# A change to a kernel

A Trainium2 kernel in raw Bass. Each change is traced through the code before it is run; then its result is given, and at the end why.

## The inputs

From the reference program:

~~~python
kernel_name = 'mk_recurrent_d1_jaxref_r8_281d79'
~~~

The reference program's inputs, by name, type and shape:

~~~text
L0_attn_x: float32 [16, 256, 128]
L0_attn_Wq: float32 [128, 128]
L0_attn_Aq: float32 [128, 8]
L0_attn_Bq: float32 [8, 128]
L0_attn_Wk: float32 [128, 128]
L0_attn_Ak: float32 [128, 8]
L0_attn_Bk: float32 [8, 128]
L0_attn_Wv: float32 [128, 128]
L0_attn_Av: float32 [128, 8]
L0_attn_Bv: float32 [8, 128]
L0_attn_Wp: float32 [128, 128]
L0_ffn_W1: float32 [8, 128, 512]
L0_ffn_b1: float32 [8, 512]
L0_ffn_W2: float32 [8, 512, 128]
L0_ffn_b2: float32 [8, 128]
L0_ffn_Wr: float32 [128, 8]
L0_ffn_br: float32 [8]
~~~

## The kernel

This version passes the check below. Parts that the changes do not touch are left out, as marked.

~~~python
from contextlib import ExitStack
import numpy as np
import concourse.bass as bass
import concourse.mybir as mybir
F32 = mybir.dt.float32
BF16 = mybir.dt.bfloat16
I32 = mybir.dt.int32
U32 = mybir.dt.uint32
ALU = mybir.AluOpType
ACT = mybir.ActivationFunctionType
AX = mybir.AxisListType
P = 128
NB, T, D = 16, 256, 128
NT = NB * T // P
H, DH = 16, 8
NP = H // 2
BLK = 64
NBLK = T // BLK
RANK = 8
LORA_SCALE = 16 / RANK
E, HID = 8, 512
VL = BLK
NC_H = HID // P
W2, NB1, CROW = HID, HID + NC_H * D, HID + NC_H * D + NC_H
WB = CROW + D
SLOT_TILES = (NB * T + E * (P - 1)) // P
# ... lines 27 to 38 stand in the diff
NX = len(XT)
XT_OF = {b: m for m, (b0, b1) in enumerate(XT) for b in range(b0, b1)}
NORM_VEC, NORM_ACT = (0, 1), (2, 4, 5)
NORM_POOL = tuple(n for n in range(NT) if n not in NORM_VEC + NORM_ACT)
UNITS = ([(3, (p, p + 1)) for p in range(0, NP, 2)] + [(2, (p, p + 1)) for p in range(0, NP, 2)]
         + [(1, tuple(range(p, p + 4))) for p in (0, 4)] + [(0, tuple(range(NP)))])
NU = len(UNITS)
# ... lines 46 to 52 left out
AHEAD = 4
TURN_O, PROJECT, TURN_MAX, TURN_BACK, VALUES_OF, OUT = 1, 1, 2, 3, 3, 4
# ... lines 55 to 57 left out
TILES_AT = {place: tuple(t for t, at in enumerate(PLACES) if at == place) for place in PLACES}
QUADS = (SLOT_TILES + 3) // 4
# ... lines 60 to 68 stand in the diff
CHUNK = 4
CHUNKS = NT // CHUNK
# ... lines 71 to 76 left out
def bank_uses():
# ... lines 78 to 92 left out
    for i in range(NB):
        for g, units in enumerate(GROUPS):
# ... lines 95 to 122 left out
            if (i, g) in TURN_AT:
                act.append(("rows", TURN_AT[i, g]))
# ... lines 125 to 128 left out
                    vec.append(("y", t - 1))
    vec.append(("o_tok", NB - 1))
# ... lines 131 to 142 stand in the diff
            return ctx.enter_context(nc.sbuf_tensor(name, shape, dt))
        def sem(name):
            return ctx.enter_context(nc.semaphore(name))
        banks = [ctx.enter_context(nc.psum_tensor(f"bank{i}", [P, 512], F32)) for i in range(8)]
        vec_bank, act_bank, pv_bank = banks[0:4], banks[4:7], banks[7]
# ... lines 148 to 156 left out
        ident_b = cb[:, 2 * BLK:2 * BLK + P]
        before_b = cb[:, 2 * BLK + P:2 * BLK + 2 * P]
        later_b = cb[:, 2 * BLK + 2 * P:2 * BLK + 2 * P + 2 * (NT + 1) * E].rearrange("p (h c) -> p h c", h=2)
        one_b = cb[:, 2 * BLK + 2 * P + 2 * (NT + 1) * E:2 * BLK + 2 * P + 2 * (NT + 1) * E + 1]
        dense = sb("dense", [P, 4 * P + E])
        w_raw = dense[:, 0:3 * P].rearrange("p (n d) -> p n d", n=3)
        wp_sb = dense[:, 3 * P:4 * P]
# ... lines 164 to 170 stand in the diff
        b1_sb = sb("b1_sb", [P, E, NC_H])
        b1_cols = sb("b1_cols", [P, E, NC_H, E])
        zeros = sb("zeros", [P, D])
        x_all = sb("x_all", [P, NT, D])
        xn_all = sb("xn_all", [P, NT, D])
        xnT_all = sb("xnT_all", [P, NB, T])
        s_all = xnT_all[:, :, :].rearrange("p b (j d) -> p (b j) d", d=D)
        stats = sb("stats", [P, NT, 6])
# ... lines 179 to 185 stand in the diff
        r32 = sb("r32", [P, 4, NT])
        r8 = sb("r8", [P, 8, E])
        r8i = sb("r8i", [P, 2, E], I32)
        slot_of = sb("slot_of", [P, NT], U32)
# ... lines 190 to 204 stand in the diff
        o2T = sb("o2T", [P, 2 * P])
        w_all = sb("w_all", [P, E, WB])
        w_slots = sb("w_slots", [P, 3, WB])
# ... lines 208 to 214 stand in the diff
        y_tok = xn_all
# ... lines 216 to 222 stand in the diff
            w_done xs_in0 xs_in1 y_out0 y_out1 y_out2
            gathered0 gathered1 gathered2 gathered3 gathered4 gathered5 gathered6 gathered7 tanh_done gate_done gated_done
            added added_vec last_done stored""".split()
        S = {n: sem(n) for n in names}
        vec_full, vec_empty = ([sem(f"vec_{n}{k}") for k in range(4)] for n in ("full", "empty"))
        act_full, act_empty = ([sem(f"act_{n}{k}") for k in range(3)] for n in ("full", "empty"))
        def wait(eng, name, value):
            if value > 0:
                eng.wait_ge(S[name], value)
# ... lines 232 to 234 left out
        def wait_vec_full(eng, *key):
            k, use = VEC[key]
            eng.wait_ge(vec_full[k], use + 1)
            return vec_bank[k], vec_empty[k]
        def wait_act_full(eng, *key):
            k, use = ACTS[key]
            eng.wait_ge(act_full[k], use + 1)
            return act_bank[k], act_empty[k]
        def wait_vec_emptied(eng, *key):
            k, use = VEC[key]
            eng.wait_ge(vec_empty[k], use + 1)
# ... lines 246 to 251 stand in the diff
            def load_x(c, n0, n1):
                sp.dma_start(x_all[:, n0:n1, :], x_tiles[:, n0:n1, :]).then_inc(S[f"x_in{c}"], 16)
            load_x(0, 0, 4)
            sp.dma_start(cf[:, :], const_f32).then_inc(S["ident_in"], 16)
            load_x(1, 4, 8)
            sp.dma_start(cb[:, :], const_bf16).then_inc(S["masks_in"], 16)
# ... lines 258 to 287 stand in the diff
            def load_rows(q):
                tiles = min(4, SLOT_TILES - 4 * q)
                if q == 0:
                    sp.wait_ge(S["scattered"], 16 * NT)
                if q >= 2:
                    k, use = ACTS["rows", q - 2]
                    sp.wait_ge(act_full[k], use + 1)
                sp.dma_start(xs_slot[:, q % 2, 0:tiles, :],
                             xs_dram[4 * q * P:(4 * q + tiles) * P].rearrange("(j p) d -> p j d", p=P)).then_inc(S[f"xs_in{q % 2}"], 16)
            def store_y(t):
                wait_vec_emptied(sp, "y", t)
                sp.dma_start(y_dram[t * P:(t + 1) * P, :], y_slot[:, t % 3, :]).then_inc(S[f"y_out{t % 3}"], 16)
            def store_out(c):
                if c < POOL_ADDS:
                    sp.wait_ge(S["added"], c + 1)
                else:
                    sp.wait_ge(S["added_vec"], c + 1 - POOL_ADDS)
                tiles = slice(CHUNK * c, CHUNK * (c + 1))
                sp.dma_start(out_tiles[:, tiles, :], y_tok[:, tiles, :]).then_inc(S["stored"], 16)
# ... lines 307 to 319 stand in the diff
                    if (i, g) in ROWS_AT:
                        load_rows(ROWS_AT[i, g])
# ... lines 322 to 329 left out
            sp.wait_ge(S["added_vec"], CHUNKS - POOL_ADDS)
            sp.dma_start(out_tiles[:, NT - 4:NT - 2, :], y_tok[:, NT - 4:NT - 2, :]).then_inc(S["stored"], 16)
            sp.wait_ge(S["last_done"], 1)
            sp.dma_start(out_tiles[:, NT - 2:NT, :], y_tok[:, NT - 2:NT, :]).then_inc(S["stored"], 16)
            sp.wait_ge(S["stored"], (CHUNKS + 1) * 16)
        @block.gpsimd
        def _(pool):
# ... lines 337 to 342 stand in the diff
            for r in range(2):
# ... lines 344 to 353 stand in the diff
                for n in range(n0, n1):
                    pool.indirect_dma_start(xs_dram[:, :], bass.IndirectOffsetOnAxis(slot_of[:, n:n + 1], axis=0),
                                            xn_all[:, n, :], None).then_inc(S["scattered"], 16)
            def gather(c):
                for n in range(CHUNK * c, CHUNK * (c + 1)):
                    pool.indirect_dma_start(y_tok[:, n, :], None, y_dram[:, :],
                                            bass.IndirectOffsetOnAxis(slot_of[:, n:n + 1], axis=0)).then_inc(S[f"gathered{c}"], 16)
# ... lines 361 to 376 left out
            third_part(4)
            for n in range(20, NT):
# ... lines 379 to 385 stand in the diff
            scatter(0, 6)
            third_part(6)
# ... lines 388 to 398 left out
            for c in range(CHUNKS):
                gather(c)
                if POOL_LAG <= c < POOL_LAG + POOL_ADDS:
# ... lines 402 to 415 stand in the diff
                act.activation(ln[:, 4, g], ln[:, 3, g], ACT.Sqrt).then_inc(S["std_done"], 1)
            def normalise(n):
                act.wait_ge(S["nmr_done"], 1 if n < 4 else 2)
                act.activation(xn_all[:, n, :], x_all[:, n, :], ACT.Identity, bias=nmr[:, n:n + 1], scale=rstd[:, n:n + 1]).then_inc(S["xn_act"], 1)
            def keep_xT(m):
                b0, b1 = XT[m]
# ... lines 422 to 436 stand in the diff
                for a in range(2):
                    half = slice(HALF * a, HALF * (a + 1))
                    last = act.activation(v_halves[b % 2][half, :, a, 0:DH], bank[half, 0:T].rearrange("p (c d) -> p c d", d=DH), ACT.Copy)
                    if a == 0:
                        last.then_inc(S["v_half_done"], 1)
# ... lines 442 to 473 stand in the diff
                if b > 0:
                    wait_act_full(act, "s", b - 1)
                act.activation(o2T[:, :], bank[:, 0:2 * P], ACT.Copy).then_inc(emptied, 1)
            def out_s(b):
                bank, emptied = wait_act_full(act, "s", b)
                act.activation(s_all[:, 2 * b:2 * b + 2, :], bank[:, 0:2 * D].rearrange("p (j d) -> p j d", d=D), ACT.Copy, scale=0.5).then_inc(emptied, 1)
            def gate_tanh(c):
                tiles = slice(CHUNK * c, CHUNK * (c + 1))
                act.wait_ge(S[f"gathered{c}"], 16 * CHUNK)
                wait(act, "gate_done", c - 1)
                act.activation(gate_e[c % 2], y_tok[:, tiles, :], ACT.Tanh, scale=0.5).then_inc(S["tanh_done"], 1)
            def turn_rows(q):
                bank, emptied = wait_act_full(act, "rows", q)
                tiles = min(4, SLOT_TILES - 4 * q)
                act.activation(xsT_slot[:, q % 2, 0:tiles, :].rearrange("p j k -> p (j k)"), bank[:, 0:tiles * P], ACT.Copy).then_inc(emptied, 1)
            def copy_weights(t):
# ... lines 490 to 492 left out
                act.activation(w_slot[t % 3], w_all[:, bass.ds(e, 1), :].rearrange("p o f -> p (o f)"), ACT.Copy).then_inc(S["w_done"], 1)
            def keep_o(b):
# ... lines 495 to 497 left out
                act.activation(oT[:, :], pv_bank[:, :], ACT.Copy).then_inc(S["oT_done"], 1)
            for i in range(NB):
                for g, units in enumerate(GROUPS):
                    for u in units:
                        n, pairs, ln_u = lens(u)
                        w, m = ln_u * len(pairs), i * NU + u
                        if m >= PROBS:
                            act.wait_ge(S["pv_ps"], (m - PROBS) // NU * NPV + BURST_OF[(m - PROBS) % NU] + 1)
                        bank, emptied = wait_act_full(act, "scores", i, u)
                        act.activation(probs[:, m % PROBS, 0:w], bank[:, 0:w], ACT.Exp).then_inc(emptied, 1)
# ... lines 508 to 543 left out
        def _(dve):
            seq = [0]
            def then(ins):
                seq[0] += 1
                ins.then_inc(S["dve_seq"], 1)
                dve.wait_ge(S["dve_seq"], seq[0])
            def moments(c, n0, n1):
# ... lines 551 to 557 stand in the diff
                dve.tensor_tensor(ln[:, 0, g], mean_e, mean_o, ALU.add)
                dve.tensor_tensor(ln[:, 1, g], mean_e, mean_o, ALU.subtract)
                then(dve.tensor_tensor(ln[:, 2, g], m2_e, m2_o, ALU.add))
                then(dve.tensor_tensor(ln[:, 1, g], ln[:, 1, g], ln[:, 1, g], ALU.mult))
                then(dve.tensor_scalar(ln[:, 2, g], ln[:, 2, g], 1.0 / D, EPS, ALU.mult, ALU.add))
                dve.scalar_tensor_tensor(ln[:, 3, g], ln[:, 1, g], 0.25, ln[:, 2, g], ALU.mult, ALU.add).then_inc(S["var_done"], 1)
# ... lines 564 to 569 left out
                dve.scalar_tensor_tensor(nmr[:, g], ln[:, 0, g], -0.5, rstd[:, g], ALU.mult, ALU.mult).then_inc(S["nmr_done"], 1)
# ... lines 571 to 573 left out
            def remainder(b):
                r = b % 2
                bank, emptied = wait_vec_full(dve, "qk", b)
# ... lines 577 to 583 stand in the diff
            dve.wait_ge(S["lora_ps"], 1)
            for n in range(3):
                dst = w_eff[:, n, :] if n < 2 else w_v[:, :, :]
                parts_of = (lambda a: a) if n < 2 else (lambda a: a.rearrange("p (a x) -> p a x", a=2))
                last = dve.scalar_tensor_tensor(dst, parts_of(pv_bank[:, n * P:(n + 1) * P]), LORA_SCALE, parts_of(w_raw[:, n, :]),
# ... lines 589 to 600 stand in the diff
                dve.tensor_reduce(row_max[b % 2][:, n, pairs[0]:pairs[-1] + 1],
                                  bank[:, 0:ln_u * len(pairs)].rearrange("p (c k) -> p c k", k=ln_u), AX.X, ALU.max).then_inc(emptied, 1)
            def max_parts(b, n):
                r = b % 2
                if n == 0:
                    for u in range(NU):
# ... lines 607 to 612 stand in the diff
                    dve.scalar_tensor_tensor(nmax_rem[:, :, :], row_max[r][:, :, :], -1.0, nmax[r][:, :, 0, :],
                                             ALU.mult, ALU.subtract).then_inc(S["nmax_r"], 1)
                if n == 2:
                    dve.wait_ge(S["nmax_r"], b + 1)
                    dve.tensor_copy(nmax[r][:, :, 1, :], nmax_rem[:, :, :]).then_inc(S["nmax2"], 1)
                if n == 3:
                    dve.wait_ge(S["nmax2"], b + 1)
                    dve.tensor_tensor(nmax[r][:, :, 2, :], nmax_rem[:, :, :], nmax[r][:, :, 1, :], ALU.subtract).then_inc(S["nmax3"], 1)
# ... lines 621 to 623 left out
            def keep_logits(m):
                b0, b1 = XT[m]
                tiles = slice(2 * b0, 2 * b1)
                bank, emptied = wait_vec_full(dve, "logits", m)
                if m == 0:
                    dve.wait_ge(S["biases_in"], 32)
                dve.tensor_tensor(logits[:, tiles, :], bank[:, 0:2 * (b1 - b0) * E].rearrange("p (n e) -> p n e", e=E),
                                  br_sb[:, :].unsqueeze(1).to_broadcast([P, 2 * (b1 - b0), E]), ALU.add).then_inc(emptied, 1)
            def choose():
# ... lines 633 to 638 left out
                dve.tensor_tensor(onehot_b[:, :, :], iota3, r32[:, 1, :].unsqueeze(2).to_broadcast(shape), ALU.is_equal).then_inc(S["onehot_done"], 1)
# ... lines 640 to 649 left out
            def token_slots():
                bank, emptied = wait_vec_full(dve, "rank")
                dve.tensor_tensor(m3[1], bank[:, 0:NT * E].rearrange("p (n e) -> p n e", e=E),
                                  r8[:, 4, :].unsqueeze(1).to_broadcast(shape), ALU.add).then_inc(emptied, 1)
# ... lines 654 to 664 left out
            def bias_columns():
                dve.wait_ge(S["biases_in"], 32)
                dve.tensor_scalar(w_all[:, :, NB1:CROW], b1_sb[:, :, :], -1.0, None, ALU.mult).then_inc(S["b1_done"], 1)
                then(dve.tensor_scalar(b1_cols[:, :, :, :], b1_sb[:, :, :].unsqueeze(3).to_broadcast([P, E, NC_H, E]), 0.0, None, ALU.max))
                flat = b1_cols[:, :, :, :].rearrange("p e c k -> p (e c k)")
# ... lines 670 to 681 stand in the diff
            for u in range(NU):
                unit_max(1, u)
            def divide(b, second):
                k, use = VEC["o_tok", b]
                ov = vec_bank[k][:, :].rearrange("p (c k) -> p c k", k=16)
                if not second:
                    dve.wait_ge(vec_full[k], use + 1)
                    dve.reciprocal(rz[:, :], ov[:, :, DH]).then_inc(S["rz_done"], 1)
                else:
# ... lines 691 to 693 left out
                    dve.tensor_tensor(o_tok[:, :, :].rearrange("p j (c d) -> p (j c) d", d=DH), ov[:, :, 0:DH],
                                      rz[:, :].unsqueeze(2).to_broadcast([P, 2 * H, DH]), ALU.mult).then_inc(vec_empty[k], 1)
            def relu(t):
# ... lines 697 to 699 left out
                dve.tensor_tensor(hT[:, t % 2], vec_bank[k][:, :].rearrange("p (c k) -> p c k", c=NC_H),
                                  w_slot[t % 3][:, NB1:CROW].unsqueeze(2).to_broadcast([P, NC_H, P]), ALU.max).then_inc(vec_empty[k], 1)
            def keep_y(t):
                bank, emptied = wait_vec_full(dve, "y", t)
                wait(dve, f"y_out{t % 3}", 16 * (t // 3))
                dve.tensor_tensor(y_slot[:, t % 3, :], bank[:, 0:D], w_slot[t % 3][:, CROW:WB], ALU.add).then_inc(emptied, 1)
            def crow_to_diag():
                bank, emptied = wait_vec_full(dve, "crow")
                dve.tensor_tensor(crow_diag, bank[0:E, 0:D].unsqueeze(1).to_broadcast([E, E, D]),
                                  ident_f[0:E, 0:E].unsqueeze(2).to_broadcast([E, E, D]), ALU.mult).then_inc(emptied, 1)
            def crow_keep(h):
                bank, emptied = wait_vec_full(dve, "crow", h)
                dve.tensor_copy(w_all[:, 4 * h:4 * h + 4, CROW:WB], bank[:, :].rearrange("p (e d) -> p e d", d=D)).then_inc(emptied, 1)
# ... lines 713 to 776 left out
        def _(pe):
# ... lines 778 to 787 left out
            pe.wait_ge(S["zero_src"], 1)
# ... lines 789 to 795 stand in the diff
                last = pe.matmul(pv_bank[:, n * P:(n + 1) * P], lora_b[:, n, :], lora_a[:, n, :], start=(n == 0), stop=True,
                                 skip_group_check=True)
# ... lines 798 to 802 left out
            def turn(m):
                b0, b1 = XT[m]
# ... lines 805 to 822 left out
            def route(m):
                b0, b1 = XT[m]
# ... lines 825 to 837 left out
            def rank():
                wait_act_emptied(pe, "counts")
                bank, full = begin_vec("rank")
                pe.matmul(bank[:, 0:NT * E], before_b, onehot_b[:, :, :].rearrange("p n e -> p (n e)"), start=True, stop=False,
                          skip_group_check=True)
                for h in range(2):
                    for c0, c1 in ((0, NT * E), (NT * E, (NT + 1) * E)):
# ... lines 845 to 855 stand in the diff
                for a in range(2):
                    rows, to = slice(HALF * a, HALF * (a + 1)), slice(HALF * (1 - a), HALF * (2 - a))
                    pe.matmul(bank[to, c * ln_u:(c + 1) * ln_u], q[rows, p, n * BLK:(n + 1) * BLK], k[rows, p, 0:(n + 1) * BLK],
                              start=(c == 0), stop=False, skip_group_check=True)
            def max_mask(u, bank, full):
                n, pairs, ln_u = lens(u)
                for a in range(2):
                    rows, to = slice(HALF * a, HALF * (a + 1)), slice(HALF * (1 - a), HALF * (2 - a))
                    last = pe.matmul(bank[to, 0:ln_u * len(pairs)].rearrange("p (c k) -> p c k", k=ln_u)[:, :, n * BLK:], ident_b[rows, rows],
                                     mask_qk[rows].unsqueeze(1).to_broadcast([HALF, len(pairs), BLK]), start=False, stop=True,
                                     skip_group_check=True)
                last.then_inc(full, 1)
            def scores_pair(b, u, c, bank):
# ... lines 869 to 871 left out
                for a in range(2):
                    rows = slice(HALF * a, HALF * (a + 1))
                    pe.matmul(bank[rows, c * ln_u:(c + 1) * ln_u], k[rows, p, kb * BLK:(kb + 1) * BLK], q[rows, p, kb * BLK:],
                              start=(c == 0), stop=False, skip_group_check=True)
            def scores_mask(u, bank, full):
                n, pairs, ln_u = lens(u)
                for a in range(2):
                    rows = slice(HALF * a, HALF * (a + 1))
                    last = pe.matmul(bank[rows, 0:ln_u * len(pairs)].rearrange("p (c k) -> p c k", k=ln_u)[:, :, 0:BLK], ident_b[rows, rows],
                                     mask_kq[rows].unsqueeze(1).to_broadcast([HALF, len(pairs), BLK]), start=False, stop=True,
                                     skip_group_check=True)
# ... lines 883 to 889 left out
                max_mask(u, bank, full)
# ... lines 891 to 897 stand in the diff
                if b + 2 < NB:
# ... lines 899 to 906 left out
            def values(b, burst):
                if burst == 0:
                    pe.wait_ge(S["v_half_done"], b + 1)
                    wait_act_emptied(pe, "v", b)
                    wait(pe, "oT_done", b)
                for w in BURSTS[burst]:
                    n, pairs, ln_u = lens(w)
                    kb = NBLK - 1 - n
                    wait_act_emptied(pe, "scores", b, w)
                    for c, p in enumerate(pairs):
                        j, half = p % 4, p // 4
                        last = pe.matmul(pv_bank[32 * j:32 * j + 32, half * T + kb * BLK:(half + 1) * T], v_diag[b % 2][:, kb, p, :],
                                         probs[:, (b * NU + w) % PROBS, c * ln_u:(c + 1) * ln_u], start=(kb == 0 and half == 0), stop=(kb == NBLK - 1),
                                         skip_group_check=True)
                last.then_inc(S["pv_ps"], 1)
# ... lines 922 to 931 stand in the diff
                bank, full = begin_vec("o_tok", b)
                for j in range(2):
                    for g in range(2):
                        last = pe.transpose(bank[:, (j * 2 + g) * P:(j * 2 + g + 1) * P], oT[:, g * T + j * P:g * T + (j + 1) * P], ident_f)
# ... lines 936 to 955 left out
            def hidden(t):
                pe.wait_ge(S["w_done"], t + 1)
                wait_act_emptied(pe, "rows", t // 4)
# ... lines 959 to 970 left out
            def constant_rows():
                pe.wait_ge(S["experts_in"], 16 * E)
                pe.wait_ge(S["b1_cols_done"], NC_H)
                bank, full = begin_vec("crow")
                for e in range(E):
                    for c in range(NC_H):
                        pe.matmul(bank[0:E, 0:D], b1_cols[:, e, c, :], w_all[:, e, W2 + c * D:W2 + (c + 1) * D], start=(e == 0 and c == 0), stop=False)
                pe.matmul(bank[0:E, 0:D], ones_f[0:E, 0:E], b2_sb, start=False, stop=True).then_inc(full, 1)
            def spread_rows(h):
                wait_vec_emptied(pe, "crow")
# ... lines 981 to 986 stand in the diff
            pe.wait_ge(S["w_eff_done"], 1)
# ... lines 988 to 990 left out
            project_v(0)
# ... lines 992 to 998 stand in the diff
                if u in (3, 5, 7):
                    route((u - 3) // 2)
            for u in range(NU):
# ... lines 1002 to 1048 left out
def shape_constants():
    def bf16_bits(a):
        u = np.asarray(a, np.float32).view(np.uint32)
        return ((u + 0x7fff + ((u >> 16) & 1)) >> 16).astype(np.uint16)
    def value(bits):
        return (bits.astype(np.uint32) << 16).view(np.float32)
    f = np.zeros((P, 2 * P + 64), np.float32)
    f[:, 0:P] = np.eye(P)
    f[:, P:2 * P] = 1.0
    f[:, 2 * P:2 * P + E] = np.arange(E) - E
    f[:, 2 * P + 8:2 * P + 8 + SLOT_TILES] = np.arange(SLOT_TILES)
    f[0:BLK, 2 * P + 50] = 1
    f[BLK:, 2 * P + 51] = 1
    i, j = np.arange(P)[:, None] % BLK, np.arange(BLK)[None, :]
    n, m = np.arange(P)[:, None], np.arange(P)[None, :]
    rows, columns = np.arange(NT * E)[:, None], np.arange((NT + 1) * E)[None, :]
    later = (rows % E == columns % E) & (rows // E < columns // E)
    later = later.reshape(2, P, (NT + 1) * E).transpose(1, 0, 2).reshape(P, 2 * (NT + 1) * E)
    b = np.concatenate([np.where(j > i, NEG, 0), np.where(j < i, NEG, 0), n == m, n < m, later, np.ones((P, 2))], axis=1)
    start = 2.0 ** (-2.0 ** (-(np.log2(H) - 3)))
    slope = np.array([start * start ** h for h in range(H)], np.float32).astype(np.float64)
    rise = slope.reshape(NP, 2).T[:, :, None] * np.arange(T)
    rise = rise.reshape(2, NP * T)
    cut, rest = [], rise
    for _ in range(3):
        cut.append(value(bf16_bits(rest)))
        rest = rest - cut[-1].astype(np.float64)
    q, k = np.zeros((2, 2, DH, NP * T)), np.zeros((2, 2, DH, NP * T))
# ... lines 1077 to 1085 stand in the diff
    from concourse.bass_utils import run_bass_kernel_spmd
    def pair_order(w):
        w = np.asarray(w)
        return w.reshape(w.shape[0], NP, 2, DH).transpose(0, 2, 3, 1).reshape(w.shape[0], H * DH)
    def halves(w):
        w = np.asarray(w)
# ... lines 1092 to 1098 stand in the diff
                                   np.asarray(L0_attn_Wp).T, np.asarray(L0_ffn_Wr)], axis=1),
# ... lines 1100 to 1107 stand in the diff
    args = [nc.dram_tensor(n, a.shape, mybir.dt.from_np(a.dtype), kind="ExternalInput").ap() for n, a in arrays.items()]
    out = nc.dram_tensor("out", (NB, T, D), F32, kind="ExternalOutput").ap()
    program(nc, *args, out)
    r = run_bass_kernel_spmd(nc, [arrays], core_ids=[0])
    return r.results[0]["out"]
~~~

## The check

Each version is built for the chip and then run in the instruction-level simulator with its race detector on. The run must end, and the outputs must be finite and agree with the reference within bounds. A version can fail by a data race, a semaphore race, a deadlock, NaN or inf, wrong values, a read of memory that it has not written, or a refusal by the build. The simulator fills memory that was never written with NaN and refuses most reads of bytes that still belong to an earlier tile.

## Change 1, to the kernel above

~~~diff
--- before.py
+++ after.py
@@ -27,12 +27,15 @@
 EPS = 1e-5
 LN_GROUPS = (slice(0, 4), slice(4, 8), slice(8, NT))
 NEG = -1e30
-PLACES_Q = ((0, 1, 2), (3, 5), (4,))
-PLACES_K = ((2, 3, 4), (0, 5), (1,))
-COPIES = [len(q) + len(k) for q, k in zip(PLACES_Q, PLACES_K)]
+PLACES_BOTH = ((2,), (5,), ())
+PLACES_Q = ((0, 1), (3,), (4,))
+PLACES_K = ((3, 4), (0,), (1,))
+COPIES = [len(both) + len(q) + len(k) for both, q, k in zip(PLACES_BOTH, PLACES_Q, PLACES_K)]
+PART_BUFS = 4
 ROW_STEP = 8
 CONST_SLOT, MAX_SLOT = 6, 7
-FIRST_MAX = 5 * ROW_STEP + MAX_SLOT
+FIRST_MAX, MAX_STEP = ROW_STEP + MAX_SLOT, 2 * ROW_STEP
+MAX_PARTS = 4
 HALF = 64
 STACKS = 4
 XT = ((0, 1), (1, 2)) + tuple((b, b + 2) for b in range(2, NB, 2))
@@ -60,9 +63,12 @@
 ROWS_PLACE = divmod(FIRST_TILE - 1, NG)
 TURN_AT = {PLACES[max(4 * q - 2, 0)]: q for q in range(1, QUADS)} | {ROWS_PLACE: 0}
 ROWS_AT = {PLACES[4 * q - 6]: q for q in range(2, QUADS)}
-EXPERTS_AT = {(2, 1): 0, (2, 4): 4}
-CROW_AT = (4, 1)
-CROW_SPREAD_AT = (4, 2)
+ZERO_CHUNKS = 5
+CLEAR_AT = {(0, 0): 0, (0, 1): 1, (0, 2): 2, (0, 4): 3, (0, 5): 4}
+EXPERT_AT = {(1 + e // 2, 4 + e % 2): e for e in range(E)}
+K_ON_ACT = 2
+CROW_AT = (5, 1)
+CROW_SPREAD_AT = (5, 2)
 XT_AT = {divmod(m, NG): m + 3 for m in range(NX - 3)}
 LOGITS_AT = {divmod(m + 1, NG): m + 3 for m in range(NX - 3)}
 CHOOSE_AT, COUNT_AT, RANK_AT = (1, 1), (1, 2), (1, 3)
@@ -131,12 +137,12 @@
     act += [("o2T", NB - 1), ("s", NB - 1)]
     return {key: (n % 4, n // 4) for n, key in enumerate(vec)}, {key: (n % 3, n // 3) for n, key in enumerate(act)}
 VEC, ACTS = bank_uses()
-def program(nc, x, w_dense, lora, br, b1, w_experts, const_f32, const_bf16, q_const_rows, k_const_rows, zero_rows, out):
+def program(nc, x, w_dense, lora, br, b1, w_experts, const_f32, const_bf16, const_rows, zero_rows, out):
     x_tiles = x.rearrange("b (j p) d -> p (b j) d", p=P)
     out_tiles = out.rearrange("b (j p) d -> p (b j) d", p=P)
     xs_dram = nc.dram_tensor("sorted_rows", [4 * QUADS * P, D], F32).ap()
     y_dram = nc.dram_tensor("expert_rows", [SLOT_TILES * P, D], F32).ap()
-    const_bf16, q_const_rows, k_const_rows, zero_rows = (a.bitcast(BF16) for a in (const_bf16, q_const_rows, k_const_rows, zero_rows))
+    const_bf16, const_rows, zero_rows = (a.bitcast(BF16) for a in (const_bf16, const_rows, zero_rows))
     ctx = ExitStack()
     with ctx:
         def sb(name, shape, dt=F32):
@@ -164,7 +170,8 @@
         wr_sb = dense[:, 4 * P:4 * P + E]
         w_eff = sb("w_eff", [P, 2, P])
         w_v = sb("w_v", [P, 2, BLK])
-        lora_sb = sb("lora_sb", [RANK, 7 * P])
+        hT = sb("hT", [P, 2, NC_H, P])
+        lora_sb = hT[0:RANK, :, :, :].rearrange("p r c k -> p (r c k)")[:, 0:7 * P]
         lora_a, lora_b = (lora_sb[:, 3 * n * P:3 * (n + 1) * P].rearrange("p (n d) -> p n d", n=3) for n in range(2))
         b2_sb = lora_sb[:, 6 * P:7 * P]
         br_sb = sb("br_sb", [P, E])
@@ -179,7 +186,7 @@
         ln = sb("ln", [P, 8, NT])
         rstd, nmr = sb("rstd", [P, NT]), sb("nmr", [P, NT])
         rem = sb("rem", [P, 2, 2, T])
-        parts = sb("parts", [P, 2, 3, 2, T], BF16)
+        parts = sb("parts", [P, PART_BUFS, 3, 2, T], BF16)
         logits = sb("logits", [P, NT, E])
         onehot_b = sb("onehot_b", [P, NT, E], BF16)
         tile_counts = sb("tile_counts", [P, 2, P], BF16)
@@ -190,15 +197,16 @@
         te_cmp = sb("te_cmp", [1, SLOT_TILES, E])
         te_f = sb("te_f", [1, 2, SLOT_TILES])
         tile_expert = sb("tile_expert", [1, SLOT_TILES], I32)
-        q_all, k_all = sb("q_stack", [P, STACKS, NP, T], BF16), sb("k_stack", [P, STACKS, NP, T], BF16)
+        qk_all = sb("qk_stack", [P, STACKS, NP, 2, T], BF16)
+        q_all, k_all = qk_all[:, :, :, 0], qk_all[:, :, :, 1]
         q_stack, k_stack = ([a[:, s] for s in range(STACKS)] for a in (q_all, k_all))
         v_diag = [sb(f"v_diag{r}", [P, NBLK, NP, 32]) for r in range(2)]
         v_halves = [v[:, :, :, :].rearrange("p n h (c d) -> p (n h) c d", c=2) for v in v_diag]
         probs = sb("probs", [P, PROBS, 512])
         row_max = [sb(f"row_max{r}", [P, NBLK, NP]) for r in range(2)]
-        nmax = [sb(f"nmax{r}", [P, NBLK, 3, NP], BF16) for r in range(2)]
+        nmax = [sb(f"nmax{r}", [P, NBLK, MAX_PARTS, NP], BF16) for r in range(2)]
         nmax_rem = sb("nmax_rem", [P, NBLK, NP])
-        nmaxT = [sb(f"nmaxT{r}", [3 * NP, 2 * T], BF16) for r in range(2)]
+        nmaxT = [sb(f"nmaxT{r}", [2 * MAX_PARTS * NP, T], BF16) for r in range(2)]
         oT = sb("oT", [P, 512])
         rz = sb("rz", [P, 2 * H])
         o_tok = sb("o_tok", [P, 2, D])
@@ -208,7 +216,6 @@
         w_slot = [w_slots[:, r] for r in range(3)]
         xs_slot = sb("xs_slot", [P, 2, 4, D])
         xsT_slot = sb("xsT_slot", [P, 2, 4, P])
-        hT = sb("hT", [P, 2, NC_H, P])
         crow_diag = hT[0:E, :, :, :].rearrange("p r c k -> p (r c k)").rearrange("p (e d) -> p e d", e=E)
         rt = xs_slot[:, :, :, :].rearrange("p r j d -> p (r j d)")[:, 0:3 * NT * E].rearrange("p (c n) -> p c n", c=3)
         y_slot = sb("y_slot", [P, 3, D])
@@ -216,7 +223,7 @@
         gate_e = [w_slot[r][:, 0:CHUNK * D].rearrange("p (j d) -> p j d", d=D) for r in range(2)]
         names = """x_in0 x_in1 x_in2 x_in3 x_in4 dense_in ident_in masks_in biases_in zero_src zero_rows_src zeros_out lora_ps w_eff_done experts_in
             var_done std_done nmr_done dve_seq xn_vec xn_pool xn_act lg_done part1_done part2_done part3_done
-            q1_out0 q1_out1 q2_out0 q2_out1 q3_out0 q3_out1 max_zeroed0 max_zeroed1
+            q1_out0 q1_out1 q1_out2 q1_out3 q2_out0 q2_out1 q2_out2 q2_out3 q3_out0 q3_out1 q3_out2 q3_out3 nmax_zero max_zeroed0 max_zeroed1
             const_rows_in vd_zero vd_one onehot_done counts_done slots_done tile_expert_done scattered
             max_in0 max_in1 nmax1 nmax_r nmax2 nmax3
             v_half_done pv_ps oT_done rz_done b1_done b1_cols_done crow_diag_done
@@ -246,6 +253,14 @@
         def wait_act_emptied(eng, *key):
             k, use = ACTS[key]
             eng.wait_ge(act_empty[k], use + 1)
+        def store_q(eng, b, part):
+            eng.wait_ge(S[f"part{part + 1}_done"], b + 1)
+            for c in PLACES_Q[part]:
+                eng.dma_start(q_all[c::ROW_STEP, b % STACKS], parts[:, b % PART_BUFS, part, 0]).then_inc(S[f"q{part + 1}_out{b % PART_BUFS}"], 16)
+        def store_k(eng, b, part):
+            eng.wait_ge(S[f"part{part + 1}_done"], b + 1)
+            for c in PLACES_K[part]:
+                eng.dma_start(k_all[c::ROW_STEP, b % STACKS], parts[:, b % PART_BUFS, part, 1]).then_inc(S[f"q{part + 1}_out{b % PART_BUFS}"], 16)
         block = ctx.enter_context(nc.Block())
         @block.sync
         def _(sp):
@@ -258,30 +273,27 @@
             load_x(2, 8, 16)
             load_x(3, 16, 24)
             load_x(4, 24, 32)
-            def store_part(b, part):
-                r = b % 2
+            def clear_max_rows(b):
+                wait_act_emptied(sp, "scores", b - STACKS, NU - 1)
+                sp.dma_start(q_all[FIRST_MAX::MAX_STEP, b % STACKS], zero_rows.rearrange("x (p t) -> x p t", p=NP)).then_inc(S[f"max_zeroed{b % 2}"], 16)
+            def store_both(b, part):
                 sp.wait_ge(S[f"part{part + 1}_done"], b + 1)
-                for s, (stack, places) in enumerate(((q_all, PLACES_Q), (k_all, PLACES_K))):
-                    for c in places[part]:
-                        sp.dma_start(stack[c::ROW_STEP, b % STACKS], parts[:, r, part, s]).then_inc(S[f"q{part + 1}_out{r}"], 16)
-            def store_parts(b):
-                if b >= STACKS:
-                    wait_act_emptied(sp, "scores", b - STACKS, NU - 1)
-                    sp.dma_start(q_all[MAX_SLOT::ROW_STEP, b % STACKS].rearrange("x p t -> x (p t)"),
-                                 zero_rows).then_inc(S[f"max_zeroed{b % 2}"], 16)
+                for c in PLACES_BOTH[part]:
+                    sp.dma_start(qk_all[c::ROW_STEP, b % STACKS].rearrange("x p s t -> x p (s t)"),
+                                 parts[:, b % PART_BUFS, part].rearrange("p s t -> p (s t)")).then_inc(S[f"q{part + 1}_out{b % PART_BUFS}"], 16)
+            def load_max_rows(b):
+                wait_act_emptied(sp, "nmax", b)
+                sp.dma_start(q_all[FIRST_MAX::MAX_STEP, b % STACKS], nmaxT[b % 2][:, :]).then_inc(S[f"max_in{b % 2}"], 16)
+            def clear_rows(c):
+                if c == 0:
+                    sp.wait_ge(S["zero_rows_src"], 1)
+                sp.dma_start(xs_dram.rearrange("(p n r) d -> p n (r d)", p=P, n=ZERO_CHUNKS)[:, c], w_all[:, 0, 0:HID * 2]).then_inc(S["zeros_out"], 16)
+            for b in range(AHEAD):
                 for part in range(3):
-                    store_part(b, part)
-            def load_max_rows(b):
-                r = b % 2
-                wait_act_emptied(sp, "nmax", b)
-                for a in range(2):
-                    rows = slice(HALF * a + FIRST_MAX, HALF * (a + 1), ROW_STEP)
-                    sp.dma_start(q_all[rows, b % STACKS], nmaxT[r][:, (1 - a) * T:(2 - a) * T]).then_inc(S[f"max_in{r}"], 16)
-            for b in range(AHEAD):
-                store_parts(b)
-            sp.wait_ge(S["zero_rows_src"], 1)
-            sp.dma_start(xs_dram.rearrange("(p r) d -> p (r d)", p=P).rearrange("p (n f) -> p n f", n=QUADS // 2),
-                         w_all[:, 0, 0:HID * 2].unsqueeze(1).to_broadcast([P, QUADS // 2, HID * 2])).then_inc(S["zeros_out"], 16)
+                    store_both(b, part)
+                    store_q(sp, b, part)
+                    if b >= K_ON_ACT:
+                        store_k(sp, b, part)
             load_max_rows(0)
             def load_expert(e):
                 sp.dma_start(w_all[:, e, 0:NB1], w_experts[e]).then_inc(S["experts_in"], 16)
@@ -307,13 +319,24 @@
             for i in range(NB):
                 for g in range(NG):
                     if i > 0 and g == 0 and i + 3 < NB:
-                        store_parts(i + 3)
-                    if (i, g) in EXPERTS_AT:
-                        sp.wait_ge(S["zeros_out"], 16)
-                        for e in range(4):
-                            load_expert(EXPERTS_AT[i, g] + e)
-                    if g == TURN_MAX + 1 and i + 1 < NB:
-                        load_max_rows(i + 1)
+                        if i + 3 >= STACKS:
+                            clear_max_rows(i + 3)
+                        for part in range(2):
+                            store_both(i + 3, part)
+                            store_q(sp, i + 3, part)
+                            store_k(sp, i + 3, part)
+                    if g == TURN_MAX + 1:
+                        if i + 1 < NB:
+                            load_max_rows(i + 1)
+                        if i > 0 and i + 3 < NB:
+                            store_q(sp, i + 3, 2)
+                            store_k(sp, i + 3, 2)
+                    if (i, g) in CLEAR_AT:
+                        clear_rows(CLEAR_AT[i, g])
+                    if (i, g) in EXPERT_AT:
+                        if EXPERT_AT[i, g] == 0:
+                            sp.wait_ge(S["zeros_out"], 16 * ZERO_CHUNKS)
+                        load_expert(EXPERT_AT[i, g])
                     if (i, g) == ROWS_PLACE:
                         load_rows(0)
                         load_rows(1)
@@ -337,6 +360,8 @@
             pool.memset(zeros[:, :], 0.0).then_inc(S["zero_src"], 1)
             for r in range(2):
                 pool.memset(v_diag[r][:, :, :, :], 0.0).then_inc(S["vd_zero"], 1)
+            for r in range(2):
+                pool.memset(nmax[r][:, :, :, :], 0.0).then_inc(S["nmax_zero"], 1)
             pool.memset(w_all[:, 0, 0:HID * 2], 0.0).then_inc(S["zero_rows_src"], 1)
             pool.wait_ge(S["vd_zero"], 2)
             pool.wait_ge(S["ident_in"], 16)
@@ -344,10 +369,10 @@
                 pool.tensor_copy(v_halves[r][:, :, :, DH], of_half.unsqueeze(1).to_broadcast([P, NBLK * NP, 2])).then_inc(S["vd_one"], 1)
             pool.wait_ge(S["vd_one"], 2)
             def third_part(b):
-                r = b % 2
-                wait(pool, f"q3_out{r}", 16 * COPIES[2] * (b // 2))
+                r = b % PART_BUFS
+                wait(pool, f"q3_out{r}", 16 * COPIES[2] * (b // PART_BUFS))
                 pool.wait_ge(S["part2_done"], b + 1)
-                pool.tensor_tensor(parts[:, r, 2], rem[:, r], parts[:, r, 1], ALU.subtract).then_inc(S["part3_done"], 1)
+                pool.tensor_tensor(parts[:, r, 2], rem[:, b % 2], parts[:, r, 1], ALU.subtract).then_inc(S["part3_done"], 1)
             def normalise(n):
                 pool.tensor_scalar(xn_all[:, n, :], x_all[:, n, :], rstd[:, n:n + 1], nmr[:, n:n + 1], ALU.mult, ALU.add).then_inc(S["xn_pool"], 1)
             def scatter(n0, n1):
@@ -379,7 +404,7 @@
                 normalise(n)
             third_part(5)
             pool.wait_ge(S["slots_done"], 1)
-            pool.wait_ge(S["zeros_out"], 16)
+            pool.wait_ge(S["zeros_out"], 16 * ZERO_CHUNKS)
             pool.wait_ge(S["xn_vec"], len(NORM_VEC))
             pool.wait_ge(S["xn_pool"], len(NORM_POOL))
             pool.wait_ge(S["xn_act"], len(NORM_ACT))
@@ -402,14 +427,13 @@
                     add_x(c - POOL_LAG)
         @block.scalar
         def _(act):
-            act.dma_start(lora_sb[:, :], lora).then_inc(S["dense_in"], 16)
+            act.dma_start(lora_sb, lora).then_inc(S["dense_in"], 16)
             act.dma_start(dense[:, :], w_dense).then_inc(S["dense_in"], 16)
-            for stack, src in ((q_all, q_const_rows), (k_all, k_const_rows)):
-                for j in range(2):
-                    act.dma_start(stack[CONST_SLOT + j::ROW_STEP].rearrange("x s p t -> x s (p t)"),
-                                  src[j].unsqueeze(1).to_broadcast([P // ROW_STEP, STACKS, NP * T])).then_inc(S["const_rows_in"], 16)
-            act.dma_start(br_sb[:, :], br.partition_broadcast(P)).then_inc(S["biases_in"], 16)
-            act.dma_start(b1_sb[:, :, :], b1).then_inc(S["biases_in"], 16)
+            act.activation(ln[:, 7, 0:1], ln[:, 7, 1:2], ACT.Sqrt, scale=0.0)
+            def load_const_rows(j):
+                act.dma_start(qk_all[CONST_SLOT + j::ROW_STEP].rearrange("x b p s t -> x b (p s t)"),
+                              const_rows[j].unsqueeze(1).to_broadcast([P // ROW_STEP, STACKS, 2 * NP * T])).then_inc(S["const_rows_in"], 16)
+            load_const_rows(0)
             def deviation(group):
                 g = LN_GROUPS[group]
                 act.wait_ge(S["var_done"], group + 1)
@@ -422,15 +446,15 @@
                 bank, emptied = wait_act_full(act, "xT", m)
                 act.activation(xnT_all[:, b0:b1, :].rearrange("p b t -> p (b t)"), bank[:, 0:(b1 - b0) * T], ACT.Copy).then_inc(emptied, 1)
             def first_part(b):
-                r = b % 2
+                r = b % PART_BUFS
                 bank, _ = wait_vec_full(act, "qk", b)
-                wait(act, f"q1_out{r}", 16 * COPIES[0] * (b // 2))
+                wait(act, f"q1_out{r}", 16 * COPIES[0] * (b // PART_BUFS))
                 act.activation(parts[:, r, 0], bank[:, :].rearrange("p (s t) -> p s t", s=2), ACT.Copy).then_inc(S["part1_done"], 1)
             def second_part(b):
-                r = b % 2
+                r = b % PART_BUFS
                 wait_vec_emptied(act, "qk", b)
-                wait(act, f"q2_out{r}", 16 * COPIES[1] * (b // 2))
-                act.activation(parts[:, r, 1], rem[:, r], ACT.Copy).then_inc(S["part2_done"], 1)
+                wait(act, f"q2_out{r}", 16 * COPIES[1] * (b // PART_BUFS))
+                act.activation(parts[:, r, 1], rem[:, b % 2], ACT.Copy).then_inc(S["part2_done"], 1)
             def keep_v(b):
                 wait(act, "pv_ps", (b - 1) * NPV)
                 bank, emptied = wait_act_full(act, "v", b)
@@ -442,32 +466,41 @@
                 last.then_inc(emptied, 1)
             def max_rows(b):
                 r = b % 2
-                wait(act, f"max_in{r}", 32 * (b // 2))
+                wait(act, f"max_in{r}", 16 * (b // 2))
                 bank, emptied = wait_act_full(act, "nmax", b)
-                act.activation(nmaxT[r][:, :], bank[0:3 * NP, :], ACT.Copy).then_inc(emptied, 1)
+                act.activation(nmaxT[r][:, :], bank[0:2 * MAX_PARTS * NP, 0:T], ACT.Copy).then_inc(emptied, 1)
             def counts():
                 bank, emptied = wait_act_full(act, "counts")
                 act.activation(tile_counts[:, :, :], bank[:, 0:2].unsqueeze(2).to_broadcast([P, 2, P]), ACT.Copy).then_inc(emptied, 1)
             deviation(0)
+            load_const_rows(1)
             normalise(2)
             keep_xT(0)
             deviation(1)
             first_part(0)
             keep_xT(1)
             second_part(0)
+            store_k(act, 0, 0)
             first_part(1)
+            store_k(act, 0, 1)
+            second_part(1)
             normalise(4)
             normalise(5)
-            second_part(1)
+            store_k(act, 0, 2)
+            keep_xT(2)
+            store_k(act, 1, 0)
+            first_part(2)
+            store_k(act, 1, 1)
+            second_part(2)
+            store_k(act, 1, 2)
+            first_part(3)
+            second_part(3)
             act.wait_ge(S["vd_one"], 2)
             keep_v(0)
-            keep_xT(2)
-            first_part(2)
-            second_part(2)
-            first_part(3)
-            second_part(3)
+            act.dma_start(br_sb[:, :], br.partition_broadcast(P)).then_inc(S["biases_in"], 16)
+            act.dma_start(b1_sb[:, :, :], b1).then_inc(S["biases_in"], 16)
+            deviation(2)
             max_rows(0)
-            deviation(2)
             act.activation(ln[:, 7, 0:1], ln[:, 4, 0:1], ACT.Exp, scale=-1.0)
             def out_o2T(b):
                 bank, emptied = wait_act_full(act, "o2T", b)
@@ -551,7 +584,7 @@
                 dve.wait_ge(S[f"x_in{c}"], 16)
                 for n in range(n0, n1):
                     last = dve.bn_stats(stats[:, n, :], x_all[:, n, :])
-                then(last)
+                return last
             def statistics(group):
                 g = LN_GROUPS[group]
                 mean_e, m2_e, mean_o, m2_o = (stats[:, g, c] for c in (1, 2, 4, 5))
@@ -577,7 +610,7 @@
                 dve.wait_ge(S["part1_done"], b + 1)
                 wait(dve, "part3_done", b - 1)
                 dve.tensor_tensor(rem[:, r], bank[:, :].rearrange("p (s t) -> p s t", s=2), parts[:, r, 0], ALU.subtract).then_inc(emptied, 1)
-            moments(0, 0, 4)
+            then(moments(0, 0, 4))
             statistics(0)
             for n in NORM_VEC:
                 normalise(n)
@@ -589,12 +622,12 @@
                                                 ALU.mult, ALU.add)
             then(last)
             dve.tensor_scalar(w_eff[:, 0, :], w_eff[:, 0, :], float(DH) ** -0.5, None, ALU.mult).then_inc(S["w_eff_done"], 1)
-            moments(1, 4, 8)
+            then(moments(1, 4, 8))
             statistics(1)
             remainder(0)
             remainder(1)
-            for c in range(2, 5):
-                moments(c, 8 * c - 8, 8 * c)
+            moments(2, 8, 16)
+            moments(3, 16, NT - NU)
             def unit_max(b, u):
                 n, pairs, ln_u = lens(u)
                 bank, emptied = wait_vec_full(dve, "max", b, u)
@@ -607,6 +640,7 @@
                         wait_vec_emptied(dve, "max", b, u)
                     if b >= 2:
                         wait_act_full(dve, "nmax", b - 2)
+                    dve.wait_ge(S["nmax_zero"], 2)
                     dve.tensor_scalar(nmax[r][:, :, 0, :], row_max[r][:, :, :], -1.0, None, ALU.mult).then_inc(S["nmax1"], 1)
                 if n == 1:
                     dve.wait_ge(S["nmax1"], b + 1)
@@ -670,12 +704,16 @@
                 for c in range(NC_H):
                     dve.tensor_copy(flat[:, c * E::NC_H * E + 1][:, 0:E], b1_sb[:, :, c]).then_inc(S["b1_cols_done"], 1)
             for u in range(NU):
+                if u == 0:
+                    remainder(2)
+                if u == 2:
+                    remainder(3)
                 unit_max(0, u)
-                if u == 1:
-                    remainder(2)
-                    remainder(3)
+                n = NT - NU + u
+                last = moments(1 + n // 8, n, n + 1)
                 if u in (3, 5, 7):
                     keep_logits((u - 3) // 2)
+            then(last)
             for n in range(4):
                 max_parts(0, n)
             statistics(2)
@@ -789,7 +827,7 @@
             cold = zeros[:, :].bitcast(BF16)
             def warm(count):
                 for n in range(count):
-                    pe.matmul(pv_bank[:, :], cold[:, 0:P], cold.unsqueeze(1).to_broadcast([P, 2, 2 * D]), start=True, stop=True)
+                    pe.matmul(vec_bank[3][:, :], cold[:, 0:P], cold.unsqueeze(1).to_broadcast([P, 2, 2 * D]), start=True, stop=True)
             warm(8)
             pe.wait_ge(S["dense_in"], 32)
             for n in range(3):
@@ -845,11 +883,10 @@
                         last = pe.matmul(bank[:, c0:c1], tile_counts[:, h, :], later_b[:, h, c0:c1], start=False, stop=(h == 1), skip_group_check=True)
                 last.then_inc(full, 1)
             def stack_ready(b):
-                r = b % 2
                 for part in range(3):
-                    pe.wait_ge(S[f"q{part + 1}_out{r}"], 16 * COPIES[part] * (b // 2 + 1))
+                    pe.wait_ge(S[f"q{part + 1}_out{b % PART_BUFS}"], 16 * COPIES[part] * (b // PART_BUFS + 1))
                 if b >= STACKS:
-                    pe.wait_ge(S[f"max_zeroed{r}"], 16 * ((b - STACKS) // 2 + 1))
+                    pe.wait_ge(S[f"max_zeroed{b % 2}"], 16 * ((b - STACKS) // 2 + 1))
             def max_pair(b, u, c, bank):
                 n, pairs, ln_u = lens(u)
                 q, k, p = q_stack[b % STACKS], k_stack[b % STACKS], pairs[c]
@@ -891,7 +928,7 @@
             def scores(b, u):
                 if u == 0:
                     stack_ready(b)
-                    pe.wait_ge(S[f"max_in{b % 2}"], 32 * (b // 2 + 1))
+                    pe.wait_ge(S[f"max_in{b % 2}"], 16 * (b // 2 + 1))
                     if b + 2 < NB:
                         stack_ready(b + 2)
                 bank, full = begin_act("scores", b, u)
@@ -922,10 +959,10 @@
             def turn_max(b):
                 pe.wait_ge(S["nmax3"], b + 1)
                 bank, full = begin_act("nmax", b)
-                by_block = bank[0:3 * NP, :].rearrange("p (a n k) -> p n a k", a=2, n=NBLK)
                 for n in range(NBLK):
-                    last = pe.matmul(by_block[:, n], nmax[b % 2][:, n].rearrange("p c h -> p (c h)"),
-                                     ident_b.rearrange("p (a k) -> p a k", a=2), start=(n == 0), stop=True, skip_group_check=True)
+                    for a in range(2):
+                        last = pe.matmul(bank[MAX_PARTS * NP * a:MAX_PARTS * NP * (a + 1), n * BLK:(n + 1) * BLK], nmax[b % 2][:, n].rearrange("p c h -> p (c h)"),
+                                         ident_b[:, HALF * (1 - a):HALF * (2 - a)], start=(n == 0), stop=True, skip_group_check=True)
                 last.then_inc(full, 1)
             def turn_o(b):
                 pe.wait_ge(S["oT_done"], b + 1)
@@ -981,6 +1018,7 @@
                 bank, full = begin_vec("crow", h)
                 pe.matmul(bank[:, :], ones_f[0:E, :], crow_diag[:, 4 * h:4 * h + 4, :].rearrange("p e d -> p (e d)"),
                           start=True, stop=True).then_inc(full, 1)
+            warm(10)
             pe.wait_ge(S["lora_ps"], 1)
             pe.wait_ge(S["ident_in"], 16)
             turn(0)
@@ -992,7 +1030,7 @@
             turn(2)
             project(2)
             project(3)
-            pe.wait_ge(S["const_rows_in"], 16 * 4)
+            pe.wait_ge(S["const_rows_in"], 16 * 2)
             pe.wait_ge(S["masks_in"], 16)
             for u in range(NU):
                 max_scores(0, u)
@@ -1077,9 +1115,9 @@
     for c in range(3):
         q[0, :, c], k[0, :, c] = 1, -cut[c]
         q[0, :, 3 + c], k[0, :, 3 + c] = cut[c], 1
-        k[1, :, 5 + c] = 1
-    q, k = (a.reshape(2, 2 * DH, NP * T) for a in (q, k))
-    return f, bf16_bits(b), bf16_bits(q), bf16_bits(k)
+        k[1, :, 1 + 2 * c] = 1
+    rows = np.stack([a.reshape(2, 2 * DH, NP, T) for a in (q, k)], axis=3).reshape(2, 2 * DH, 2 * NP * T)
+    return f, bf16_bits(b), bf16_bits(rows)
 def kernel(L0_attn_x, L0_attn_Wq, L0_attn_Aq, L0_attn_Bq, L0_attn_Wk, L0_attn_Ak, L0_attn_Bk, L0_attn_Wv, L0_attn_Av,
            L0_attn_Bv, L0_attn_Wp, L0_ffn_W1, L0_ffn_b1, L0_ffn_W2, L0_ffn_b2, L0_ffn_Wr, L0_ffn_br):
     import concourse.bacc as bacc
@@ -1092,7 +1130,7 @@
         return w.reshape(w.shape[0], NP, 2, DH).transpose(0, 2, 1, 3).reshape(w.shape[0], H * DH)
     w1, w2, b1 = (np.asarray(a) for a in (L0_ffn_W1, L0_ffn_W2, L0_ffn_b1))
     w_experts = np.concatenate([w1, w2.reshape(E, NC_H, P, D).transpose(0, 2, 1, 3).reshape(E, P, NC_H * D)], axis=2)
-    const_f32, const_bf16, q_rows, k_rows = shape_constants()
+    const_f32, const_bf16, const_rows = shape_constants()
     arrays = {
         "x": L0_attn_x,
         "w_dense": np.concatenate([pair_order(np.asarray(L0_attn_Wq).T), pair_order(np.asarray(L0_attn_Wk).T), halves(np.asarray(L0_attn_Wv).T),
@@ -1100,8 +1138,8 @@
         "lora": np.concatenate([pair_order(np.asarray(L0_attn_Aq).T), pair_order(np.asarray(L0_attn_Ak).T), halves(np.asarray(L0_attn_Av).T),
                                 *(np.asarray(a) for a in (L0_attn_Bq, L0_attn_Bk, L0_attn_Bv, L0_ffn_b2))], axis=1),
         "br": L0_ffn_br, "b1": b1.reshape(E, NC_H, P).transpose(2, 0, 1), "w_experts": w_experts,
-        "const_f32": const_f32, "const_bf16": const_bf16, "q_const_rows": q_rows, "k_const_rows": k_rows,
-        "zero_rows": np.zeros((2 * DH, NP * T), np.uint16),
+        "const_f32": const_f32, "const_bf16": const_bf16, "const_rows": const_rows,
+        "zero_rows": np.zeros((2 * MAX_PARTS, NP * T), np.uint16),
     }
     arrays = {n: np.ascontiguousarray(a) for n, a in arrays.items()}
     nc = bacc.Bacc("TRN2", target_bir_lowering=False, num_devices=1)
~~~

### Trace

1. The hunks, in diff order.
- Constants: `PLACES_BOTH`, `COPIES`, `PART_BUFS = 4`, `FIRST_MAX`, `MAX_STEP`, `MAX_PARTS`.
- Schedule: `CLEAR_AT`, `EXPERT_AT`, `CROW_AT`.
- `program` takes one `const_rows`; `lora_sb` becomes a view of `hT`; `parts` gets 4 slots.
- `q_stack` and `k_stack` merge into `qk_all`; `nmax` has 4 parts and `nmaxT` 64 partitions.
- Semaphores `q*_out2`, `q*_out3` and `nmax_zero` are added.
- SP: `store_q`/`store_k`/`store_both`, `clear_max_rows`, `clear_rows`, one `load_max_rows` DMA.
- Pool: memsets of `nmax`, a wait for five clears.
- Scalar: a new first `activation` on `ln[:, 7]`, constant rows in two DMAs, reordered prelude.
- Vector: `moments` spread over the `unit_max` loop, `remainder(2)`/`remainder(3)` moved.
- PE: `warm` into `vec_bank[3]`, a second `warm(10)`, `turn_max` on two quadrants.
- Host: `const_rows`, `zero_rows` of 8 rows.

2. Do the copies match their counts? `COPIES` is 1+2+2 = 5, 1+1+1 = 3 and 0+1+1 = 2. For one `b`, part 0 issues one `store_both`, two `store_q` and two `store_k`: 5. Part 1 issues 3, part 2 issues 2. For `b` of 0 and 1, `store_k` runs on the scalar queue, the rest on SP. `stack_ready(b)` waits `16 * COPIES[part] * (b // 4 + 1)`: 80, 48, 32 for b = 0..3, and 160, 96, 64 for b = 4. `first_part(4)` waits for 80 on `q1_out0`, so batch 4 increments only after batch 0's have all landed. The Trainium skill's page on DMA says that only the full increment shows landed data; every wait here is for the full count. Closed.

3. Do the places agree? Q slots for part 0 are 2,0,1, part 1 5,3, part 2 4; K slots are 2,3,4, then 5,0, then 1. These are the former sets. `qk_all[c::8, s]` gives [16, 8, 2, 256], viewed as [16, 8, 512], 65,536 elements, as does `parts` at [128, 512]. Good.

4. Maximum rows: `FIRST_MAX` = 15, step 16, so partitions 15, 31, ..., 127, eight rows of 8 x 256. `nmaxT` is [64, 256] with partition 32a + 8c + h; half a = 0 takes rows 15, 31, 47, 63. The host sets `k[1, :, 1 + 2 * c] = 1` for c = 0..2, which is rows 15, 31, 47 in each half. Row 63 has k = 0 and q = part 3, which is zeroed by the pool and never written by `max_parts`. `dve.wait_ge(S["nmax_zero"], 2)` precedes the first `nmax` write, and PE waits `nmax3` after it. Consistent.

5. `turn_max`: outputs are `bank[32a:32a+32, 64n:64n+64]`, stationary [128, 32], moving [128, 64]. `start=(n == 0)` fires once in each quadrant. The Trainium skill's PSUM page makes the cleared region the bank times the quadrants written, so a = 1 does not clear a = 0. Scalar reads 64 rows by 256 columns, all written. `max_in` drops to 16 for each batch, matching the single DMA.

6. Zero rows: `SLOT_TILES` = 5112 // 128 = 39, `QUADS` = 10, so `xs_dram` has 5,120 rows; by p = 128 and n = 5 that is r = 8, r*d = 1024 = `HID * 2`. Five DMAs give 80, which pool and expert 0 wait for. Experts 1..7 follow expert 0 on SP. Keys with g = 5 need `NG` above 5; `GROUPS` is left out, so that stays open without a finding. Expert 7 goes at (4, 5), before `CROW_AT` (5, 1).

7. Does `hT` clash with `lora_sb`? 896 of 1024 columns fit. `b2_sb` is read by the last matmul of `constant_rows`; `crow_to_diag` writes `crow_diag` only after that bank is full. The DMA into it is awaited by `dense_in` 32. The later `relu` follows `w_done`, whose rows include the CROW columns. Closed on the printed lines.

8. Could the scalar prelude deadlock? `store_k(act, 0, 2)` needs `part3_done` 1, which needs `part2_done` 1, issued earlier by the scalar engine. `store_k(act, 1, 2)` needs 2, likewise. `first_part(3)` needs bank qk 3; `second_part(3)` needs `remainder(3)`, placed at u = 2, before `keep_logits(0)` at u = 3 waits `biases_in` 32. The bias DMAs come after `second_part(3)` and `keep_v(0)`, so that wait is met. `deviation(2)` needs `statistics(2)`, which follows `max_parts(0, n)` and not `max_rows(0)`. No cycle appears in the printed lines.

9. `moments`: n runs 21..31, c = 1 + n // 8 gives 3, 3, 3, then 4. `then(last)` comes after the loop and before `statistics(2)`. `warm(10)` writes `vec_bank[3]` before any turn or projection, so no other engine is in it. Net SBUF growth is about 6144 + 128 - 3584 - 1024 = 1664 bytes in each partition.

10. The new scalar instruction: `act.activation(ln[:, 7, 0:1], ln[:, 7, 1:2], ACT.Sqrt, scale=0.0)`. Who writes `ln[:, 7, 1:2]` first? It stands behind only two `dma_start` lines, into `lora_sb` and `dense`, and no wait precedes it. `ln` is allocated by `sb("ln", [P, 8, NT])` with no memset among the printed pool lines. The printed writers use ln indices 0 to 4; the older dummy writes `ln[:, 7, 0:1]`, another column and much later, from the already written `ln[:, 4, 0:1]`. Even an unseen writer of index 7 could not be ordered before this instruction, since it waits for nothing.

11. Does `scale=0.0` make the read harmless? The Trainium skill's ScalarE page gives `func(scale * in + bias)` as a fused multiply-add on each input element, so the input is fetched; NaN times 0 is NaN. The result in `ln[:, 7, 0:1]` is overwritten by the Exp dummy and no printed line reads it, so the output would not carry it. The read of unwritten bytes itself is nevertheless certain on every schedule.

12. Weighing: the copy counts, maximum rows, clears and bank uses hold. The fault met first, and on every schedule, is the table-preloading `Sqrt` that reads 128 never-written values as one of the scalar engine's first instructions. The forecast is a refusal for reading unwritten memory; the remaining doubt is whether a dead NaN is let through.

Verdict before the run: it reads memory that it has not written, or goes out of bounds (chance of passing: 22 in 100).

### Result

The version read memory that it had not written, or went out of bounds.

~~~text
RuntimeError: Attempt to read data for sbuf tensor ln (id: 20) accessed memory that's uninitialized
~~~

## Trying a fix

Steps 10 to 12 already found this fault. The message names sbuf tensor `ln` (id: 20) as uninitialized, matching the early `Sqrt` that reads `ln[:, 7, 1:2]`. A repair can supply written input; `zeros`, after `zero_src` reaches 1, keeps the early table load.

~~~diff
--- before.py
+++ after.py
@@ -430,5 +430,6 @@
             act.dma_start(lora_sb, lora).then_inc(S["dense_in"], 16)
             act.dma_start(dense[:, :], w_dense).then_inc(S["dense_in"], 16)
-            act.activation(ln[:, 7, 0:1], ln[:, 7, 1:2], ACT.Sqrt, scale=0.0)
+            act.wait_ge(S["zero_src"], 1)
+            act.activation(ln[:, 7, 0:1], zeros[:, 0:1], ACT.Sqrt, scale=0.0)
             def load_const_rows(j):
                 act.dma_start(qk_all[CONST_SLOT + j::ROW_STEP].rearrange("x b p s t -> x b (p s t)"),
~~~

The pool engine's first printed instruction fills all of `zeros` and raises `zero_src` without waiting, so the scalar wait is always met and the read is ordered after the write. The input is 0, the result finite, and no space or count changes. The remaining risk is a second fault hidden behind this very early one: the four-slot `parts` counts, the `hT` view or the reordered scalar prelude. Their printed lines hold, which favours a pass. Chance of passing: 82 in 100.

The patched version gave wrong values.

~~~text
output 0 (16, 256, 128): relative error 8.113e-01 (under 2e-2 is asked for); farthest at (7, 134, 40): -190.19268798828125 for 108.21650695800781
~~~

### A second try, on top of the first

The run shows that the first fault is gone and that another one, which it hid, now shows. Output 0 has relative error 8.113e-01, farthest in batch 7. Change 1 gives `parts` four slots, and `first_part(b)` writes slot `b % PART_BUFS`. In `remainder(b)` the line `r = b % 2` stays, and `parts[:, r, 0]` is subtracted from the bank. For batch 7 the first part lies in slot 3, but slot 1 is read, which holds batch 5; batches 2, 3 and 6 slip likewise. `rem` is then no rounding remainder, and parts two and three carry another batch's projection into the scores. The repair must read slot `b % PART_BUFS` there, while `rem` keeps its two slots. `second_part` and `third_part` already separate the two indices, so no other printed line needs it.

~~~diff
--- before.py
+++ after.py
@@ -611,5 +611,5 @@
                 dve.wait_ge(S["part1_done"], b + 1)
                 wait(dve, "part3_done", b - 1)
-                dve.tensor_tensor(rem[:, r], bank[:, :].rearrange("p (s t) -> p s t", s=2), parts[:, r, 0], ALU.subtract).then_inc(emptied, 1)
+                dve.tensor_tensor(rem[:, r], bank[:, :].rearrange("p (s t) -> p s t", s=2), parts[:, b % PART_BUFS, 0], ALU.subtract).then_inc(emptied, 1)
             then(moments(0, 0, 4))
             statistics(0)
~~~

`part1_done` at `b + 1` orders the read after the write of the right slot. The slot is rewritten only by `first_part(b + 4)`, later on the scalar engine than `second_part(b)`, which waits until the `qk` bank is emptied by this very subtraction. So no new race or count arises, and the remainders become exact again. A further value fault in left-out lines is the remaining doubt; the printed maximum rows and constants agree. Chance of passing: 93 in 100.

The patched version passed the check.

The patched version passed the check; it was not run on a chip. Both patches cure their faults: a written input, and the slot index in `remainder`. The first forecast's "Their printed lines hold" was false, since the printed `remainder` line read `parts[:, r, 0]`. The new wait also holds back the constant-row DMAs behind it on the scalar queue; placing the wait and the `Sqrt` after `load_const_rows(0)` would spare the first of them.

## Why change 1 failed

Two rules decide the case. The first is the check's: an `activation` on float32 data may not read SBUF bytes that were never written. In the passing kernel the only printed dummy activation read `ln[:, 4, 0:1]`, which `deviation` writes.

The second follows from the code: a reader of a rotating buffer must come to the slot in which the writer put the data that it needs, whatever expression gives the index. Before the change `first_part` and `remainder` both used `b % 2` on two slots, so they agreed. Waits on `part1_done` order the read after a write, but they do not choose the slot.

On a chip (not run) the unwritten read is likely harmless: the result lands in `ln[:, 7, 0:1]`, which no printed line reads. The wrong slot does not depend on the simulator, since the address is fixed by the code.

The trace in hindsight. Steps 10 and 11 decided the first result: no writer of `ln[:, 7, 1:2]`, no wait, and a zero scale that still fetches. The result settles the doubt left in step 12, whether a dead NaN is let through. `NG` in step 6 and the `third_part` calls behind step 8 lie in left-out lines.

The trace missed the second fault. Step 2 closed the counts of the four slots but did not compare the slot indices of the writers and readers of `parts`. The index agrees by chance for every `b` with `b % 4` of 0 or 1, and is wrong for the other half of the batches.

To carry over. When an instruction is added, even a dummy activation, find the write of its input and what orders that write before the read; on a float32 input such as `ln`, a scale of zero does not cancel the read. When a buffer's slot count changes, check the slot index in every writer and every reader, context lines included.
